# A change to a kernel

A Trainium2 kernel in raw Bass. Each change is traced through the code before it is run; then its result is given, and at the end why.

## The kernel

This version passes the check below. Parts that the changes do not touch are left out, as marked.

~~~python
from contextlib import ExitStack
import numpy as np
import concourse.bass as bass
from concourse import mybir
ALU = mybir.AluOpType
ACT = mybir.ActivationFunctionType
AXX = mybir.AxisListType.X
F32 = mybir.dt.float32
F16 = mybir.dt.float16
BF16 = mybir.dt.bfloat16
P = 128
C = 64
B = 32
HB = B // 2
SIDE = 16
HW = SIDE * SIDE
COLS = HB * HW
TW = 512
TILES = COLS // TW
PADW = SIDE + 1
PADI = PADW * PADW
# ... lines 22 to 26 left out
E = 16
HID = 128
SEG = [(0, 7), (7, 7), (14, 2)]
XSCALE = 2.0 ** 10
LAYOUT = {
# ... lines 32 to 35 left out
    "rest": dict(dw1_w=9, dw1_s=1, dw1_b=1, f1_w1=256, f1_s1=1, f1_b1=1, f1_w2=256, f1_s2=1, f1_b2=1,
                 center=128, mean=128, pair=128, fold=128, group16=128, fc1=32, ln_g=32, ln_b=32, fc2=128,
# ... lines 38 to 43 left out
class StageSemaphores:
    def __init__(self, nc, prefix):
        self.nc, self.prefix, self.made = nc, prefix, []
    def __call__(self, name):
        self.made.append(self.nc.alloc_semaphore(f"{self.prefix}_{name}"))
        return self.made[-1]
    def __enter__(self):
        return self
    def __exit__(self, *_):
        self.nc.clear_and_free_semaphores(self.made)
        self.nc.all_engine_barrier()
class Mem:
    pass
def tile_of(ap, t):
    return ap[:, bass.ds(t * TW, TW)]
# ... lines 59 to 62 left out
def conv_ffn_stage(nc, m, layer, out, stats=None):
# ... lines 64 to 67 left out
    with ExitStack() as c:
        def sb(name, shape, dt=F32):
            return c.enter_context(nc.sbuf_tensor(f"L{layer}_{name}", shape, dt))
        sem = c.enter_context(StageSemaphores(nc, f"L{layer}"))
# ... lines 72 to 82 left out
        down_done, branch_ready, out_ready, stat_ready = (sem("down_done"), sem("branch_ready"),
                                                          sem("out_ready"), sem("stat_ready"))
        block = c.enter_context(nc.Block())
        if layer == 0:
            @block.sync
            def _(sp):
                xd = m.x.rearrange("(h g b) c n -> g h c b n", h=2, b=4)
                for g in range(4):
                    if g == 0:
                        sp.dma_start(m.chunk["conv0"][:], m.dram["conv0"]).then_inc(m.conv0_landed, 16)
                    for h in range(2):
                        sp.dma_start(xin[C * h:C * h + C, g * 1024:(g + 1) * 1024].rearrange(
                            "p (b n) -> p b n", b=4), xd[g, h]).then_inc(x_landed[g], 16)
                for name, s in (("attn", m.attn_landed), ("rest", m.rest_landed)):
                    sp.dma_start(m.chunk[name][:], m.dram[name]).then_inc(s, 16)
                sp.dma_start(m.w12[:], m.dram["w12"]).then_inc(m.moe_landed, 16)
                sp.dma_start(m.w3[:], m.dram["w3"]).then_inc(m.moe_landed, 16)
        @block.gpsimd
        def _(pool):
            if layer == 0:
                pool.memset(m.xpad[:], 0.0).then_inc(pad_zeroed, 1)
                pool.wait_ge(pad_zeroed, 1)
                for g in range(4):
                    pool.wait_ge(x_landed[g], 32)
                    for a in range(2):
                        pool.tensor_copy(padded(m.xpad, 2 * g + a, 0, 0),
                                         xin[:, (2 * g + a) * TW:(2 * g + a + 1) * TW].rearrange(
                                             "p (a r c) -> p a r c", a=2, r=SIDE)).then_inc(pad_ready, 1)
        @block.tensor
        def _(pe):
# ... lines 113 to 139 left out
        def _(act):
# ... lines 141 to 165 left out
        def _(dve):
# ... lines 167 to 176 left out
                dve.tensor_scalar(diag[:, q, :], p["ident"], taps[:, q:q + 1], None, ALU.mult)\
# ... lines 178 to 199 left out
def attention_stage(nc, m, x2):
# ... lines 201 to 205 left out
    with ExitStack() as c:
        def sb(name, shape, dt=F32):
            return c.enter_context(nc.sbuf_tensor(f"att_{name}", shape, dt))
        sem = c.enter_context(StageSemaphores(nc, "att"))
# ... lines 210 to 212 left out
        bias = sb("bias", [P, 1])
# ... lines 214 to 231 left out
        block = c.enter_context(nc.Block())
        bank = m.bank
# ... lines 234 to 237 left out
        def _(pool):
            pool.sem_inc(s["out_ready"], 1)
# ... lines 240 to 261 left out
        def _(pe):
# ... lines 263 to 340 left out
        def _(act):
# ... lines 342 to 366 left out
            def turned(i, n):
                act.wait_ge(s["qt_done"], U * i + n + 2)
                act.wait_ge(s["y_done"], U * i + n + 1)
                act.activation(qt[:, n % 2, :], bank[5][:, 0:P], ACT.Copy).then_inc(s["qt_ready"], 1)
# ... lines 371 to 381 left out
            with act.Fori(0, TILES // 2) as i:
# ... lines 383 to 402 left out
                for j, (u0, nu) in enumerate(chunks):
                    act.wait_ge(s["proj_done"], 5 * i + j + 1)
                    act.activation(proj[:, u0 * P:(u0 + nu) * P], bank[proj_bank[j]][:, 0:nu * P], ACT.Identity,
                                   bias=bias[:, 0:1]).then_inc(s["proj_ready"], 1)
        @block.vector
        def _(dve):
# ... lines 409 to 413 left out
            dve.tensor_tensor(inv_sc[:], sc[:, 2, :], sc[:, 3, :], ALU.add).then_inc(s["inv_ready"], 1)
# ... lines 415 to 420 left out
            dve.tensor_scalar(floor[:], inv_sc[:], 1e-6, None, ALU.mult).then_inc(s["inv_ready"], 1)
# ... lines 422 to 431 left out
                dve.tensor_tensor(b[:, 0], kps, over3(pos[:]), ALU.add).then_inc(s["inv_ready"], 1)
# ... lines 433 to 505 left out
def weight_scale_stage(nc, m):
    p = m.par
    with ExitStack() as c:
        sem = c.enter_context(StageSemaphores(nc, "ws"))
        top = c.enter_context(nc.sbuf_tensor("ws_top", [P, 4], F32))
        ones = c.enter_context(nc.sbuf_tensor("ws_ones", [1, P], F32))
        step, turned, spread = sem("step"), sem("turned"), sem("spread")
        block = c.enter_context(nc.Block())
        @block.tensor
        def _(pe):
            pe.wait_ge(step, 3)
            pe.transpose(m.bank[0][0:1, 0:P], top[:, 1:2], p["ident"]).then_inc(turned, 1)
            pe.wait_ge(step, 5)
            pe.matmul(m.bank[1][:, 0:1], ones[:], top[0:1, 3:4], start=True, stop=True).then_inc(spread, 1)
        @block.vector
        def _(dve):
# ... lines 522 to 540 left out
def whiten_stage(nc, m):
    p = m.par
    with ExitStack() as c:
        def sb(name, shape, dt=F32):
            return c.enter_context(nc.sbuf_tensor(f"wh_{name}", shape, dt))
        sem = c.enter_context(StageSemaphores(nc, "wh"))
# ... lines 547 to 564 left out
        ga, bias = sb("ga", [P, HB]), sb("bias", [P, HB])
# ... lines 566 to 572 left out
        block = c.enter_context(nc.Block())
        bank = m.bank
        @block.tensor
        def _(pe):
# ... lines 577 to 631 left out
        def _(act):
# ... lines 633 to 653 left out
        def _(dve):
# ... lines 655 to 661 left out
            dve.sem_inc(s["out_ready"], 4)
            for n in range(HB):
                ins = dve.bn_aggr(mv[:, n, :], m.stats[:, n, :])
# ... lines 665 to 684 left out
            dve.tensor_reduce(sums[:, 1:2], xv[:], AXX, ALU.add).then_inc(s["sums_ready"], 1)
# ... lines 686 to 731 left out
            link(dve.scalar_tensor_tensor(sigma[:], p["ident"], 1.0 / (B * HW), sigma[:], ALU.mult, ALU.add))
            link(dve.tensor_tensor(pw[:, 3, :], sigma[:], p["ident"], ALU.mult))
            dve.tensor_reduce(sums[:, 2:3], pw[:, 3, :], AXX, ALU.add).then_inc(s["trace_in"], 1)
# ... lines 735 to 738 left out
            dve.scalar_tensor_tensor(pw[:, 0, :], p["ident"], -0.5, pw[:, 3, :], ALU.mult, ALU.add)\
# ... lines 740 to 750 left out
            link(dve.tensor_tensor(bias[:], gate[:], b[:], ALU.mult))
            dve.wait_ge(s["wb_done"], 1)
            link(dve.tensor_tensor(bias[:], bias[:], bank[0][:, 0:HB], ALU.add))
            dve.sem_inc(s["b_ready"], 1)
            def matrix(n, k):
                dve.tensor_scalar(mat[:, k, :], wP[:], a[:, bass.ds(n, 1)], None, ALU.mult).then_inc(s["scaled"], 1)
                dve.wait_ge(s["scaled"], n + 1)
                dve.scalar_tensor_tensor(mat[:, k, :], p["ident"], ga[:, bass.ds(n, 1)], mat[:, k, :],
                                         ALU.mult, ALU.add).then_inc(s["mat_ready"], 1)
            dve.wait_ge(s["wp_ready"], 1)
            with dve.Fori(0, HB // 4) as i:
                for k in range(4):
                    dve.wait_ge(s["app_done"], 4 * i + 1)
                    matrix(4 * i + k, k)
                for k in range(4):
                    n = 4 * i + k
                    dve.wait_ge(s["app_done"], n + 2)
# ... lines 768 to 773 stand in the diff
    with ExitStack() as c:
# ... lines 775 to 781 stand in the diff
        ex = sb("ex", [P, 2, 2, TW])
        tot, f = sb("tot", [P, 2, 4]), sb("f", [P, 4, 4])
# ... lines 784 to 977 stand in the diff
    CH = STEPS * HB
    SC = 2.0 ** 12
    with ExitStack() as c:
        def sb(name, shape, dt=F32):
# ... lines 982 to 987 stand in the diff
        vs, rest = sb("vs", [P, 3, P]), sb("rest", [P, 3, P])
        vp = [sb(f"v{k}", [P, 3, P], BF16) for k in range(3)]
        gates, ig, cell, hc, tc = (sb("gates", [P, 3, HB]), sb("ig", [P, HB]), sb("cell", [P, HB]),
                                   sb("hc", [P, HB]), sb("tc", [P, HB]))
        og = sb("og", [P, HB])
        h1, h2 = sb("h1", [P, HB], F16), sb("h2", [P, HB], F16)
        names = ("split_step w_step u_ready centred sq_ready var_done std_ready inv_ready xn_ready zeros warm z_done "
                 "gates_ready ig_ready cell_ready tc_ready og_ready h1_ready h32_ready h2_ready hc_ready "
                 "out_ready").split()
        sem = c.enter_context(StageSemaphores(nc, "ls"))
        s = {n: sem(n) for n in names}
        block = c.enter_context(nc.Block())
        bank = m.bank
        xn_bt = xn[:, 0:COLS].rearrange("p (t b) -> p b t", b=HB)
        hs_bt = hs[:].rearrange("p (t b) -> p b t", b=HB)
        xa_bt = m.xa[:].rearrange("p (b t) -> p b t", b=HB)
        @block.tensor
        def _(pe):
            pe.sem_inc(s["var_done"], 1)
            with pe.Fori(0, TILES // 4) as i:
                for k in range(4):
                    pe.wait_ge(s["xn_ready"], 4 * i + 1)
                    pe.matmul(bank[k][:], p["center"], tile_of(m.xa, 4 * i + k), start=True, stop=True)\
                      .then_inc(s["centred"], 1)
                for k in range(4):
                    pe.wait_ge(s["sq_ready"], 4 * i + k + 1)
                    pe.matmul(bank[4 + k][:], p["mean"], sq[:, k, :], start=True, stop=True)\
                      .then_inc(s["var_done"], 1)
            def prepare(chunk, b, part):
                if part == 0:
                    pe.matmul(bank[b][:, 0:3 * CH], bias[0:3, :], p["gate_sel"][0:3, :], start=True, stop=False,
# ... lines 1019 to 1023 left out
            pe.wait_ge(s["xn_ready"], TILES + 1)
# ... lines 1025 to 1048 left out
        def _(act):
            act.activation(std[:, 0, 0:1], p["ident"][:, 0:1], ACT.Sqrt).then_inc(s["warm"], 1)
            act.wait_ge(s["warm"], 1)
            with act.Fori(0, TILES // 4) as i:
                for k in range(4):
                    act.wait_ge(s["centred"], 4 * i + k + 1)
                    act.wait_ge(s["var_done"], 4 * i + 1)
                    act.activation(sq[:, k, :], bank[k][:], ACT.Square).then_inc(s["sq_ready"], 1)
                for k in range(4):
                    act.wait_ge(s["var_done"], 4 * i + k + 2)
                    act.wait_ge(s["xn_ready"], 4 * i + 1)
                    act.activation(std[:, k, :], bank[4 + k][:], ACT.Sqrt, bias=m.eps5[:, 0:1])\
                       .then_inc(s["std_ready"], 1)
            act.wait_ge(s["xn_ready"], TILES + 1)
            act.activation(std[:, 0, 0:1], p["ident"][:, 0:1], ACT.Tanh).then_inc(s["warm"], 1)
            with act.Fori(0, HW // (2 * STEPS)) as i:
                for b in range(2):
                    for q in range(STEPS):
                        t = 2 * STEPS * i + STEPS * b + q
                        act.wait_ge(s["z_done"], t + 1)
                        act.activation(gates[:], bank[b][:, 3 * q * HB:3 * (q + 1) * HB].rearrange(
                            "p (g b) -> p g b", g=3), ACT.Tanh).then_inc(s["gates_ready"], 1)
                        act.wait_ge(s["cell_ready"], t + 1)
# ... lines 1072 to 1079 stand in the diff
            pool.wait_ge(s["split_step"], 2)
            pool.tensor_tensor(m.wp[1][:], scaled, m.wp[0][:], ALU.subtract).then_inc(s["split_step"], 1)
        @block.vector
        def _(dve):
            dve.sem_inc(s["xn_ready"], 1)
            count = [0]
            def link(ins):
                count[0] += 1
                ins.then_inc(s["w_step"], 1)
# ... lines 1089 to 1093 left out
            link(dve.tensor_scalar(bias[0:3, :], p["lstm_b"][0:3, :], p["lstm_half"][0:3, :], None, ALU.mult))
# ... lines 1095 to 1099 left out
            dve.memset(xn[:, COLS:COLS + CH], 0.0)
# ... lines 1101 to 1108 left out
            with dve.Fori(0, TILES // 4) as i:
                for k in range(4):
                    t = 4 * i + k
                    dve.wait_ge(s["std_ready"], t + 1)
                    dve.reciprocal(std[:, k, :], std[:, k, :]).then_inc(s["inv_ready"], 1)
                    dve.wait_ge(s["inv_ready"], t + 1)
                    dve.tensor_tensor(xn_bt[:, bass.ds(2 * t, 2), :], bank[k][:].rearrange("p (b t) -> p b t", b=2),
                                      std[:, k, :].rearrange("p (b t) -> p b t", b=2), ALU.mult)\
                       .then_inc(s["xn_ready"], 1)
            with dve.Fori(0, HW // (2 * STEPS)) as i:
                for b in range(2):
# ... lines 1120 to 1141 left out
                    dve.scalar_tensor_tensor(x, hs_bt[:, :, bass.ds(t0, STEPS)], 1.0 / SC, x, ALU.mult, ALU.add)\
                       .then_inc(s["out_ready"], 1)
def sigmoid_attention_stage(nc, m):
    p = m.par
    with ExitStack() as c:
        def sb(name, shape, dt=F32):
            return c.enter_context(nc.sbuf_tensor(f"sg_{name}", shape, dt))
        sem = c.enter_context(StageSemaphores(nc, "sg"))
        sq, std, xn = sb("sq", [P, 2, TW]), sb("std", [P, 2, TW]), sb("xn", [P, 2, TW])
# ... lines 1151 to 1155 left out
        s = {n: sem(n) for n in names}
        block = c.enter_context(nc.Block())
        bank = m.bank
        SB = (6, 7, 3)
        @block.tensor
        def _(pe):
# ... lines 1162 to 1167 left out
                    pe.matmul(bank[k][:], p["center"], tile_of(m.xa, 2 * i + k), start=True, stop=True)\
# ... lines 1169 to 1208 left out
        def _(act):
# ... lines 1210 to 1234 left out
        def _(dve):
            dve.sem_inc(s["xt_ready"], 1)
            dve.sem_inc(s["out_ready"], 1)
            dve.memset(qz[:], 0.0).then_inc(s["zeroed"], 1)
            with dve.Fori(0, TILES // 2) as i:
                for k in range(2):
                    t = 2 * i + k
                    dve.wait_ge(s["std_ready"], t + 1)
                    dve.reciprocal(std[:, k, :], std[:, k, :]).then_inc(s["inv_ready"], 1)
                    dve.wait_ge(s["inv_ready"], t + 1)
                    dve.tensor_tensor(xn[:, k, :], bank[k][:], std[:, k, :], ALU.mult).then_inc(s["xn_ready"], 1)
                for k in range(2):
                    t = 2 * i + k
                    dve.wait_ge(s["xt_done"], t + 1)
                    dve.wait_ge(s["v_done"], 4 * t + 1)
                    dve.tensor_copy(xt[:], bank[5][:]).then_inc(s["xt_ready"], 1)
                    dve.wait_ge(s["v_done"], 4 * t + 5)
                    x = tile_of(m.xa, t)
                    dve.tensor_tensor(x, bank[k][:], x, ALU.add).then_inc(s["out_ready"], 1)
def route_stage(nc, m):
    p = m.par
    G = TILES * 4 * 2
    with ExitStack() as c:
        def sb(name, shape, dt=F32):
            return c.enter_context(nc.sbuf_tensor(f"ro_{name}", shape, dt))
        sem = c.enter_context(StageSemaphores(nc, "ro"))
        sq, std, xn = sb("sq", [P, 2, TW]), sb("std", [P, 2, TW]), sb("xn", [P, 2, TW])
# ... lines 1262 to 1270 left out
        block = c.enter_context(nc.Block())
        bank = m.bank
        @block.tensor
        def _(pe):
# ... lines 1275 to 1278 left out
                    pe.matmul(bank[k][:], p["center"], tile_of(m.xa, 2 * i + k), start=True, stop=True)\
# ... lines 1280 to 1301 left out
        def _(act):
            act.activation(std[:, 0, 0:1], p["ident"][:, 0:1], ACT.Sqrt).then_inc(s["warm"], 1)
            act.wait_ge(s["warm"], 1)
            with act.Fori(0, TILES // 2) as i:
                for k in range(2):
                    act.wait_ge(s["centred"], 2 * i + k + 1)
                    act.activation(sq[:, k, :], bank[k][:], ACT.Square).then_inc(s["sq_ready"], 1)
                for k in range(2):
                    act.wait_ge(s["var_done"], 2 * i + k + 1)
                    act.activation(std[:, k, :], bank[2 + k][:], ACT.Sqrt, bias=m.eps5[:, 0:1])\
                       .then_inc(s["std_ready"], 1)
            act.wait_ge(s["exp_in"], 1)
            act.activation(e[:], lg[:], ACT.Exp).then_inc(s["e_ready"], 1)
            for t in range(TILES):
                act.wait_ge(s["dt_done"], t + 1)
                act.activation(dt[:, t, :], bank[6 + t % 2][0:2 * E, :], ACT.Copy).then_inc(s["dt_ready"], 1)
        @block.sync
        def _(sp):
            for t in range(TILES):
                sp.wait_ge(s["dt_ready"], t + 1)
                sp.dma_start(m.route[:, :, t, :].rearrange("h e n -> (h e) n"), dt[:, t, :])\
                  .then_inc(s["stored"], 16)
            sp.wait_ge(s["stored"], 16 * TILES)
        @block.vector
        def _(dve):
            dve.sem_inc(s["lg_ready"], 1)
            dve.sem_inc(s["xn_ready"], 1)
# ... lines 1329 to 1335 left out
                    dve.tensor_tensor(xn[:, k, :], bank[k][:], std[:, k, :], ALU.mult).then_inc(s["xn_ready"], 1)
# ... lines 1337 to 1380 left out
def expert_stage(nc, m):
    p = m.par
    with ExitStack() as c:
        def sb(name, shape, dt=F32):
            return c.enter_context(nc.sbuf_tensor(f"ex_{name}", shape, dt))
        sem = c.enter_context(StageSemaphores(nc, "ex"))
# ... lines 1387 to 1389 left out
        s = {n: sem(n) for n in ("warm", "up1_done", "up2_done", "gated_ready", "hid_ready", "down_done",
                                 "part_ready", "acc_ready")}
        d_landed = [sem(f"d_landed{k}") for k in range(2)]
        stored = [sem(f"stored{k}") for k in range(2)]
        block = c.enter_context(nc.Block())
        bank = m.bank
        N = 2 * E
        @block.sync
        def _(sp):
# ... lines 1399 to 1422 left out
        def _(pool):
            pool.sem_inc(s["acc_ready"], 2)
            with pool.Fori(0, TILES // 2) as i:
                for k in range(2):
                    t = 2 * i + k
                    pool.wait_ge(stored[k], 32 * i + 1)
                    for e in range(E):
                        pool.wait_ge(s["part_ready"], E * t + e + 3)
                        if e:
                            pool.wait_ge(s["acc_ready"], E * t + e + 2)
                        pool.tensor_tensor(acc[:, k, :], part[:, e % 2, :],
                                           acc[:, k, :] if e else tile_of(m.xa, t), ALU.add)\
                            .then_inc(s["acc_ready"], 1)
        @block.tensor
        def _(pe):
# ... lines 1438 to 1447 left out
            def down(t, n):
                e, h = n // 2, n % 2
                pe.wait_ge(s["hid_ready"], N * t + n + 3)
                if h == 0:
                    pe.wait_ge(s["part_ready"], E * t + e + 1)
# ... lines 1453 to 1462 left out
        def _(act):
            act.sem_inc(s["gated_ready"], 2)
            act.activation(gated[:, 0, 0:1], p["ident"][:, 0:1], ACT.Silu).then_inc(s["warm"], 1)
            act.wait_ge(s["warm"], 1)
            with act.Fori(0, TILES // 2) as i:
                for k in range(2):
                    for n in range(N):
                        r = N * (2 * i + k) + n
                        act.wait_ge(s["up1_done"], r + 1)
                        act.wait_ge(s["hid_ready"], r + 1)
                        act.activation(gated[:, n % 2, :], bank[n % 2][:], ACT.Silu, scale=m.unscale[:, 0:1])\
                           .then_inc(s["gated_ready"], 1)
        @block.vector
        def _(dve):
            dve.sem_inc(s["hid_ready"], 2)
            dve.sem_inc(s["part_ready"], 2)
            with dve.Fori(0, TILES // 2) as i:
                for k in range(2):
# ... lines 1481 to 1488 left out
                    def gather(e):
                        dve.wait_ge(s["down_done"], N * t + 2 * e + 3)
                        dve.wait_ge(s["acc_ready"], E * t + e + 1)
# ... lines 1492 to 1510 left out
def build(nc, x, dram, out):
    m = Mem()
    m.x, m.dram, m.out = x, dram, out
    with ExitStack() as c:
        m.chunk = {n: c.enter_context(nc.sbuf_tensor(f"par_{n}", [P, widths(n)], F32)) for n in LAYOUT}
        m.w12 = c.enter_context(nc.sbuf_tensor("w12", [P, 2 * E * HID], F32))
        m.w3 = c.enter_context(nc.sbuf_tensor("w3", [P, E * C], F32))
        m.xpad = c.enter_context(nc.sbuf_tensor("xpad", [P, (HB + 1) * PADI + 2 * PADW + 2], F32))
        m.xa = c.enter_context(nc.sbuf_tensor("xa", [P, COLS], F32))
        m.bank = [c.enter_context(nc.psum_tensor(f"bank{k}", [P, TW], F32)) for k in range(8)]
# ... lines 1521 to 1524 left out
        m.par = param_views(m)
        m.eps5 = m.par["eps5"]
        conv_ffn_stage(nc, m, 0, m.xa)
        attention_stage(nc, m, m.xa)
        m.stats = c.enter_context(nc.sbuf_tensor("stats", [P, HB, 6], F32))
        m.wrange = c.enter_context(nc.sbuf_tensor("wrange", [P, 2], F32))
        m.wscale = c.enter_context(nc.sbuf_tensor("wscale", [P, 1], F32))
        m.unscale = c.enter_context(nc.sbuf_tensor("unscale", [P, 1], F32))
# ... lines 1533 to 1538 stand in the diff
        sigmoid_attention_stage(nc, m)
        m.route = nc.dram_tensor("route", (2, E, TILES, TW), F32, kind="Internal").ap()
        m.xs = [c.enter_context(nc.sbuf_tensor(f"xs{h}", [P, COLS], F16)) for h in range(2)]
        route_stage(nc, m)
        expert_stage(nc, m)
def both(w, cols=None):
# ... lines 1545 to 1550 left out
def rows(v):
    return np.ascontiguousarray(np.broadcast_to(v[None, :], (P, v.size)))
# ... lines 1553 to 1566 left out
def lay_out(v):
# ... lines 1568 to 1621 left out
    q["b_x_row"] = rows(np.tile(v["L2_attn_b_x"], 2))
    q["w_slice"] = heads8(v["L2_attn_W_slice"].T)
    q["b_slice"] = np.tile(v["L2_attn_b_slice"], 8)[:, None]
# ... lines 1625 to 1668 left out
~~~

## The check

Each version is built for the chip and then run in the instruction-level simulator with its race detector on. The run must end, and the outputs must be finite and agree with the reference within bounds. A version can fail by a data race, a semaphore race, a deadlock, NaN or inf, wrong values, a read of memory that it has not written, or a refusal by the build. The simulator fills memory that was never written with NaN and refuses most reads of bytes that still belong to an earlier tile. The race detector takes semaphore waits and drains, with what follows from them, as order. Queue order serves between TensorE's matmuls and transposes, except in the row-tile case below; on another engine it does not order a compute instruction's write after an earlier compute instruction's read, whatever the distance. It also counts as data races, when nothing orders them, two engines on one PSUM bank and 32-partition quadrant, reads included; two matmuls from different row tiles of one tiling mode into one bank and quadrant; and two Pool instructions in which different Q7 cores both read or both write the same 16 partitions, the cores being counted from each operand's start partition. A wait on an engine's compute instruction covers its earlier compute instructions. Most reads of SBUF or PSUM bytes last written under another tensor's name are refused, padding included.

## Change 1, to the kernel above

~~~diff
--- before.py
+++ after.py
@@ -768,6 +768,51 @@
                     x = m.xa[:, bass.ds(n * HW, HW)]
                     dve.scalar_tensor_tensor(x, bank[k + 1][:, 0:HW], bias[:, bass.ds(n, 1)], x, ALU.add, ALU.add)\
                        .then_inc(s["out_ready"], 1)
+def layer_norm_stage(nc, m, prefix, out_tile):
+    p = m.par
+    with ExitStack() as c:
+        sem = c.enter_context(StageSemaphores(nc, prefix))
+        sq = c.enter_context(nc.sbuf_tensor(f"{prefix}_sq", [P, 4, TW], F32))
+        std = c.enter_context(nc.sbuf_tensor(f"{prefix}_std", [P, 4, TW], F32))
+        s = {n: sem(n) for n in ("warm", "centred", "sq_ready", "var_done", "std_ready", "inv_ready", "xn_ready")}
+        block = c.enter_context(nc.Block())
+        bank = m.bank
+        @block.tensor
+        def _(pe):
+            with pe.Fori(0, TILES // 4) as i:
+                for k in range(4):
+                    pe.wait_ge(s["xn_ready"], 4 * i + k + 1)
+                    pe.matmul(bank[k][:], p["center"], tile_of(m.xa, 4 * i + k), start=True, stop=True)\
+                      .then_inc(s["centred"], 1)
+                for k in range(4):
+                    pe.wait_ge(s["sq_ready"], 4 * i + k + 1)
+                    pe.matmul(bank[4 + k][:], p["mean"], sq[:, k, :], start=True, stop=True)\
+                      .then_inc(s["var_done"], 1)
+        @block.scalar
+        def _(act):
+            act.activation(std[:, 0, 0:1], p["ident"][:, 0:1], ACT.Sqrt).then_inc(s["warm"], 1)
+            act.wait_ge(s["warm"], 1)
+            with act.Fori(0, TILES // 4) as i:
+                for k in range(4):
+                    act.wait_ge(s["centred"], 4 * i + k + 1)
+                    act.activation(sq[:, k, :], bank[k][:], ACT.Square).then_inc(s["sq_ready"], 1)
+                for k in range(4):
+                    act.wait_ge(s["var_done"], 4 * i + k + 1)
+                    act.wait_ge(s["xn_ready"], 4 * i + k + 1)
+                    act.activation(std[:, k, :], bank[4 + k][:], ACT.Sqrt, bias=m.eps5[:, 0:1])\
+                       .then_inc(s["std_ready"], 1)
+        @block.vector
+        def _(dve):
+            dve.sem_inc(s["xn_ready"], 1)
+            with dve.Fori(0, TILES // 4) as i:
+                for k in range(4):
+                    t = 4 * i + k
+                    dve.wait_ge(s["std_ready"], t + 1)
+                    dve.reciprocal(std[:, k, :], std[:, k, :]).then_inc(s["inv_ready"], 1)
+                    dve.wait_ge(s["inv_ready"], t + 1)
+                    dve.tensor_tensor(out_tile(t), bank[k][:].rearrange("p (b t) -> p b t", b=2),
+                                      std[:, k, :].rearrange("p (b t) -> p b t", b=2), ALU.mult)\
+                       .then_inc(s["xn_ready"], 1)
 def slice_attention_stage(nc, m):
     p = m.par
     LOG_NEG_LOG_EPS = float(np.log(-np.log(np.float32(1e-6)), dtype=np.float32))
@@ -775,7 +820,7 @@
         def sb(name, shape, dt=F32):
             return c.enter_context(nc.sbuf_tensor(f"sl_{name}", shape, dt))
         b_slice = sb("b_slice", [P, 1])
-        sq, std, xn = sb("sq", [P, 2, TW]), sb("std", [P, 2, TW]), sb("xn", [P, 2, TW])
+        x = sb("x", [P, 2, TW])
         xps = sb("xps", [P, 2, TW])
         clip, logit = sb("clip", [P, 2, TW]), sb("logit", [P, 2, TW])
         negmax = sb("negmax", [P, 2, 2])
@@ -784,194 +829,236 @@
         xpt = sb("xpt", [P, 2, 4, 2 * P])
         et = sb("et", [P, 2, TW])
         gtm, bm = sb("gtm", [P, 4, P]), sb("bm", [P, 4, P])
-        names = ("bs_ready centred sq_ready var_done std_ready inv_ready xn_ready xp_done xps_ready lt_done "
-                 "clip1 clip2 clip3 logit_ready max_ready negmax_ready ex_ready xpt_done xpt_ready et_done "
-                 "et_ready gt_done gtm_ready b_done f_step bm_ready o_done out_ready warm").split()
+        names = ("x_ready bs_ready xp_done xps_ready lt_done clip1 clip2 inv_temp logit_ready max_ready negmax_ready "
+                 "ex_ready xpt_done xpt_ready et_done et_ready gt_done gtm_ready b_done f_step bm_ready o_done "
+                 "out_ready").split()
         sem = c.enter_context(StageSemaphores(nc, "sl"))
         s = {n: sem(n) for n in names}
         block = c.enter_context(nc.Block())
         bank = m.bank
-        XP, LG, TM = (4, 7), (2, 0), (3, 1)
+        XP, XT, TM, LG, ET, GT, OB = bank[0], bank[1], bank[2], bank[3:5], bank[5], bank[6], bank[7]
+        def run(engine, step):
+            step(-1, 1, True, False)
+            with engine.Fori(0, TILES // 2 - 1) as i:
+                for k in range(2):
+                    step(2 * i + k, k, True, True)
+            step(TILES - 2, 0, True, True)
+            step(TILES - 1, 1, False, True)
         @block.tensor
         def _(pe):
-            pe.sem_inc(s["xpt_done"], 1)
-            pe.sem_inc(s["gt_done"], 1)
-            pe.sem_inc(s["o_done"], 1)
-            pe.sem_inc(s["lt_done"], 1)
-            with pe.Fori(0, TILES // 2) as i:
-                pe.wait_ge(s["out_ready"], 2 * i + 1)
-                pe.wait_ge(s["logit_ready"], 4 * i + 1)
-                for k in range(2):
-                    pe.matmul(bank[k][:], p["center"], tile_of(m.xa, 2 * i + k), start=True, stop=True)\
-                      .then_inc(s["centred"], 1)
-                for k in range(2):
-                    pe.wait_ge(s["sq_ready"], 2 * i + k + 1)
-                    pe.matmul(bank[2 + k][:], p["mean"], sq[:, k, :], start=True, stop=True)\
-                      .then_inc(s["var_done"], 1)
-                for k in range(2):
-                    t = 2 * i + k
-                    pe.wait_ge(s["xn_ready"], 2 * i + 2)
-                    for h in range(2):
-                        pe.wait_ge(s["xps_ready"], 2 * t + 1)
-                        pe.wait_ge(s["gtm_ready"], 2 * i + 1)
-                        pe.wait_ge(s["bm_ready"], 2 * i + 1)
-                        pe.matmul(bank[XP[h]][:], p["w_x"][:, h * P:(h + 1) * P], xn[:, k, :],
-                                  start=True, stop=True).then_inc(s["xp_done"], 1)
-                    pe.wait_ge(s["xpt_ready"], 2 * t + 1)
-                    pe.wait_ge(s["et_ready"], 4 * i + 1)
+            def step(t, k, first, second):
+                u = t + 1
+                def x_of(q, n=1):
+                    return x[:, 1 - k, q * P:(q + n) * P]
+                def project(h):
+                    pe.wait_ge(s["x_ready"], u + 1)
+                    pe.wait_ge(s["xps_ready"], 2 * u + h + 1)
+                    pe.matmul(XP[:], p["w_x"][:, h * P:(h + 1) * P], x_of(0, 4), start=True, stop=True)\
+                      .then_inc(s["xp_done"], 1)
+                def project_by_token(j):
+                    pe.wait_ge(s["xpt_ready"], 2 * u + j + 1)
+                    for q in range(2):
+                        mm = pe.matmul(XT[:, q * 2 * P:(q + 1) * 2 * P], x_of(2 * j + q), p["w_x"],
+                                       start=True, stop=True)
+                    mm.then_inc(s["xpt_done"], 1)
+                def logits(h):
+                    pe.wait_ge(s["xps_ready"], 2 * u + h + 2)
+                    pe.wait_ge(s["clip1"], 2 * u + h + 1)
+                    pe.wait_ge(s["logit_ready"], 2 * u + h + 1)
+                    pe.matmul(TM[:], p["w_temp"], xps[:, h, :], start=True, stop=True)
+                    pe.matmul(LG[h][:], p["w_slice"], xps[:, h, :], start=True, stop=True)\
+                      .then_inc(s["lt_done"], 1)
+                def turn(h):
+                    pe.wait_ge(s["ex_ready"], 4 * t + 2 * h + 2 + 4)
+                    pe.wait_ge(s["et_ready"], 2 * t + h + 1)
                     for q in range(4):
-                        mm = pe.matmul(bank[5 + q // 2][:, (q % 2) * 2 * P:(q % 2 + 1) * 2 * P],
-                                       xn[:, k, q * P:(q + 1) * P], p["w_x"], start=True, stop=True)
-                        if q % 2:
-                            mm.then_inc(s["xpt_done"], 1)
-                    for h in range(2):
-                        pe.wait_ge(s["xps_ready"], 2 * t + h + 2)
-                        pe.wait_ge(s["logit_ready"], 2 * t + 1)
-                        pe.matmul(bank[TM[h]][:], p["w_temp"], xps[:, h, :], start=True, stop=True)
-                        pe.matmul(bank[LG[h]][:], p["w_slice"], xps[:, h, :], start=True, stop=True)\
-                          .then_inc(s["lt_done"], 1)
-                for k in range(2):
-                    t = 2 * i + k
-                    pe.wait_ge(s["xpt_ready"], 4 * i + 5)
-                    pe.wait_ge(s["et_ready"], 2 * t + 1)
-                    for h in range(2):
-                        pe.wait_ge(s["ex_ready"], 4 * t + 2 * h + 3)
-                        for q in range(4):
-                            mm = pe.transpose(bank[5 + h][:, q * P:(q + 1) * P], ex[:, k, h, q * P:(q + 1) * P],
-                                              p["ident"])
-                        mm.then_inc(s["et_done"], 1)
+                        mm = pe.transpose(ET[:, q * P:(q + 1) * P], ex[:, k, h, q * P:(q + 1) * P], p["ident"])
+                    mm.then_inc(s["et_done"], 1)
+                if first:
+                    project(0)
+                    project_by_token(0)
+                    project(1)
+                if second:
+                    turn(0)
+                if first:
+                    logits(0)
+                if second:
+                    turn(1)
+                if first:
+                    project_by_token(1)
+                if second:
                     pe.wait_ge(s["gtm_ready"], t + 1)
+                    pe.wait_ge(s["xpt_ready"], 2 * t + 3)
                     for h in range(2):
                         pe.wait_ge(s["et_ready"], 2 * t + h + 2)
                         for b in range(2):
                             for q in (2 * b, 2 * b + 1):
-                                mm = pe.matmul(bank[4][:, (2 * h + b) * P:(2 * h + b + 1) * P],
+                                mm = pe.matmul(GT[:, (2 * h + b) * P:(2 * h + b + 1) * P],
                                                xpt[:, k, q, h * P:(h + 1) * P], et[:, h, q * P:(q + 1) * P],
                                                start=(q == 2 * b), stop=(q == 2 * b + 1))
                     mm.then_inc(s["gt_done"], 1)
+                if first:
+                    logits(1)
+                if second:
                     pe.wait_ge(s["gtm_ready"], t + 2)
-                    pe.wait_ge(s["bm_ready"], t + 1)
+                    pe.wait_ge(s["out_ready"], t + 1)
                     for n in range(4):
-                        mm = pe.matmul(bank[7][:, n * P:(n + 1) * P], gtm[:, n, :],
+                        mm = pe.matmul(OB[:, n * P:(n + 1) * P], gtm[:, n, :],
                                        p["w_out"][:, (n // 2) * P:(n // 2 + 1) * P], start=True, stop=True)
                     mm.then_inc(s["b_done"], 1)
                     pe.wait_ge(s["bm_ready"], t + 2)
-                    pe.wait_ge(s["out_ready"], t + 1)
-                    pe.wait_ge(s["logit_ready"], 4 * i + 5)
                     for b in range(2):
                         for h in range(2):
-                            mm = pe.matmul(bank[2][:, b * HW:(b + 1) * HW], bm[:, 2 * h + b, :],
+                            mm = pe.matmul(OB[:, b * HW:(b + 1) * HW], bm[:, 2 * h + b, :],
                                            ex[:, k, h, b * HW:(b + 1) * HW], start=(h == 0), stop=(h == 1))
                     mm.then_inc(s["o_done"], 1)
+            run(pe, step)
         @block.scalar
         def _(act):
-            act.sem_inc(s["ex_ready"], 1)
+            act.sem_inc(s["xps_ready"], 1)
             act.sem_inc(s["et_ready"], 1)
-            act.sem_inc(s["xps_ready"], 1)
-            act.activation(std[:, 0, 0:1], p["ident"][:, 0:1], ACT.Sqrt).then_inc(s["warm"], 1)
-            act.wait_ge(s["warm"], 1)
-            with act.Fori(0, TILES // 2) as i:
-                for k in range(2):
-                    act.wait_ge(s["centred"], 2 * i + k + 1)
-                    act.activation(sq[:, k, :], bank[k][:], ACT.Square).then_inc(s["sq_ready"], 1)
-                for k in range(2):
-                    act.wait_ge(s["var_done"], 2 * i + k + 1)
-                    act.activation(std[:, k, :], bank[2 + k][:], ACT.Sqrt, bias=m.eps5[:, 0:1])\
-                       .then_inc(s["std_ready"], 1)
-                for k in range(2):
-                    t = 2 * i + k
+            act.sem_inc(s["ex_ready"], 4)
+            def step(t, k, first, second):
+                u = t + 1
+                def turned(h):
+                    act.wait_ge(s["et_done"], 2 * t + h + 1)
+                    act.wait_ge(s["gt_done"], t + 2)
+                    act.activation(et[:, h, :], ET[:], ACT.Copy).then_inc(s["et_ready"], 1)
+                def exponentials(h):
+                    act.wait_ge(s["negmax_ready"], 2 * u + h + 1)
+                    act.wait_ge(s["o_done"], u + 1)
+                    for b in range(2):
+                        act.activation(ex[:, 1 - k, h, b * HW:(b + 1) * HW], logit[:, h, b * HW:(b + 1) * HW],
+                                       ACT.Exp, bias=negmax[:, h, b:b + 1],
+                                       accum_out=tot[:, 1 - k, 2 * h + b:2 * h + b + 1]).then_inc(s["ex_ready"], 1)
+                if first:
                     for h in range(2):
-                        act.wait_ge(s["xp_done"], 2 * t + h + 1)
-                        act.wait_ge(s["lt_done"], 2 * t + 1)
-                        act.activation(xps[:, h, :], bank[XP[h]][:], ACT.Identity, bias=p["b_x"][:, 0:1])\
+                        act.wait_ge(s["xp_done"], 2 * u + h + 1)
+                        act.wait_ge(s["lt_done"], 2 * u + h + 1)
+                        act.activation(xps[:, h, :], XP[:], ACT.Identity, bias=p["b_x"][:, 0:1])\
                            .then_inc(s["xps_ready"], 1)
-                    for h in range(2):
-                        act.wait_ge(s["negmax_ready"], 2 * t + h + 1)
-                        act.wait_ge(s["o_done"], 2 * i + 1)
-                        for b in range(2):
-                            act.activation(ex[:, k, h, b * HW:(b + 1) * HW], logit[:, h, b * HW:(b + 1) * HW],
-                                           ACT.Exp, bias=negmax[:, h, b:b + 1],
-                                           accum_out=tot[:, k, 2 * h + b:2 * h + b + 1]).then_inc(s["ex_ready"], 1)
-                for k in range(2):
-                    t = 2 * i + k
-                    for h in range(2):
-                        act.wait_ge(s["et_done"], 2 * t + h + 1)
-                        act.wait_ge(s["gt_done"], t + 1)
-                        act.activation(et[:, h, :], bank[5 + h][:], ACT.Copy).then_inc(s["et_ready"], 1)
+                if second:
+                    turned(0)
+                    turned(1)
+                if first:
+                    exponentials(0)
+                    exponentials(1)
+            run(act, step)
         @block.vector
         def _(dve):
-            dve.sem_inc(s["xpt_ready"], 1)
-            dve.sem_inc(s["bm_ready"], 1)
-            dve.sem_inc(s["gtm_ready"], 1)
-            dve.sem_inc(s["logit_ready"], 1)
-            dve.sem_inc(s["out_ready"], 1)
+            for n, start in (("clip1", 1), ("logit_ready", 2), ("xpt_ready", 1), ("gtm_ready", 1), ("out_ready", 1),
+                             ("bm_ready", 1)):
+                dve.sem_inc(s[n], start)
             dve.tensor_scalar(b_slice[:], p["b_slice"], LOG_NEG_LOG_EPS, None, ALU.subtract).then_inc(s["bs_ready"], 1)
             dve.wait_ge(s["bs_ready"], 1)
-            with dve.Fori(0, TILES // 2) as i:
-                for k in range(2):
-                    t = 2 * i + k
-                    dve.wait_ge(s["std_ready"], t + 1)
-                    dve.reciprocal(std[:, k, :], std[:, k, :]).then_inc(s["inv_ready"], 1)
-                    dve.wait_ge(s["inv_ready"], t + 1)
-                    dve.wait_ge(s["xpt_done"], 4 * i + 1)
-                    dve.tensor_tensor(xn[:, k, :], bank[k][:], std[:, k, :], ALU.mult).then_inc(s["xn_ready"], 1)
-                for k in range(2):
-                    t = 2 * i + k
-                    for j in range(2):
-                        dve.wait_ge(s["xpt_done"], 2 * t + j + 2)
-                        if k == 0:
-                            dve.wait_ge(s["gt_done"], 2 * i + 1)
-                        dve.tensor_tensor(xpt[:, k, 2 * j:2 * j + 2, :],
-                                          bank[5 + j][:].rearrange("p (q n) -> p q n", q=2),
-                                          p["b_x_row"].unsqueeze(1).broadcast_to([P, 2, 2 * P]), ALU.add)\
-                           .then_inc(s["xpt_ready"], 1)
-                    for h in range(2):
-                        n = 2 * t + h
-                        dve.wait_ge(s["lt_done"], n + 2)
-                        dve.tensor_scalar(clip[:, h, :], bank[TM[h]][:], p["b_temp"][:, 0:1], 0.4, ALU.add, ALU.min)\
-                           .then_inc(s["clip1"], 1)
-                        dve.wait_ge(s["clip1"], n + 1)
-                        dve.tensor_scalar(clip[:, h, :], clip[:, h, :], -0.4, 0.5, ALU.max, ALU.add)\
-                           .then_inc(s["clip2"], 1)
-                        dve.wait_ge(s["clip2"], n + 1)
-                        dve.reciprocal(clip[:, h, :], clip[:, h, :]).then_inc(s["clip3"], 1)
-                        dve.wait_ge(s["clip3"], n + 1)
-                        dve.wait_ge(s["ex_ready"], 4 * t + 1)
-                        dve.scalar_tensor_tensor(logit[:, h, :], bank[LG[h]][:], b_slice[:, 0:1], clip[:, h, :],
-                                                 ALU.add, ALU.mult).then_inc(s["logit_ready"], 1)
-                        dve.wait_ge(s["logit_ready"], n + 2)
-                        dve.tensor_reduce(negmax[:, h, :], logit[:, h, :].rearrange("p (b n) -> p b n", b=2),
-                                          AXX, ALU.max).then_inc(s["max_ready"], 1)
-                        dve.wait_ge(s["max_ready"], n + 1)
-                        dve.tensor_scalar(negmax[:, h, :], negmax[:, h, :], -1.0, None, ALU.mult)\
-                           .then_inc(s["negmax_ready"], 1)
-                for k in range(2):
-                    t = 2 * i + k
-                    dve.wait_ge(s["ex_ready"], 4 * t + 5)
-                    dve.reciprocal(f[:, 0, :], tot[:, k, :]).then_inc(s["f_step"], 1)
-                    dve.wait_ge(s["f_step"], 5 * t + 1)
-                    dve.tensor_tensor(f[:, 1, :], tot[:, k, :], f[:, 0, :], ALU.mult).then_inc(s["f_step"], 1)
-                    dve.wait_ge(s["f_step"], 5 * t + 2)
-                    dve.tensor_scalar(f[:, 1, :], f[:, 1, :], 1e-5, None, ALU.add).then_inc(s["f_step"], 1)
-                    dve.wait_ge(s["f_step"], 5 * t + 3)
-                    dve.reciprocal(f[:, 2, :], f[:, 1, :]).then_inc(s["f_step"], 1)
-                    dve.wait_ge(s["f_step"], 5 * t + 4)
-                    dve.tensor_tensor(f[:, 2, :], f[:, 2, :], f[:, 0, :], ALU.mult).then_inc(s["f_step"], 1)
-                    dve.wait_ge(s["f_step"], 5 * t + 5)
-                    dve.tensor_tensor(f[:, 3, :], f[:, 2, :], f[:, 0, :], ALU.mult)
-                    dve.wait_ge(s["gt_done"], t + 2)
-                    dve.tensor_tensor(gtm[:], bank[4][:].rearrange("p (n g) -> p n g", n=4),
+            def step(t, k, first, second):
+                u = t + 1
+                def tokens(j):
+                    dve.wait_ge(s["xpt_done"], 2 * u + j + 1 + 3)
+                    dve.wait_ge(s["gt_done"], u + 1)
+                    dve.tensor_tensor(xpt[:, 1 - k, 2 * j:2 * j + 2, :], XT[:].rearrange("p (q n) -> p q n", q=2),
+                                      p["b_x_row"].unsqueeze(1).broadcast_to([P, 2, 2 * P]), ALU.add)\
+                       .then_inc(s["xpt_ready"], 1)
+                def clips(h):
+                    n = 2 * u + h
+                    dve.wait_ge(s["lt_done"], n + 3)
+                    dve.tensor_scalar(clip[:, h, :], TM[:], p["b_temp"][:, 0:1], 0.4, ALU.add, ALU.min)\
+                       .then_inc(s["clip1"], 1)
+                    if second and h == 0:
+                        normaliser(0)
+                    dve.wait_ge(s["clip1"], n + 2)
+                    dve.tensor_scalar(clip[:, h, :], clip[:, h, :], -0.4, 0.5, ALU.max, ALU.add)\
+                       .then_inc(s["clip2"], 1)
+                    if second and h == 0:
+                        normaliser(1)
+                    dve.wait_ge(s["clip2"], n + 1)
+                    dve.reciprocal(clip[:, h, :], clip[:, h, :]).then_inc(s["inv_temp"], 1)
+                def scaled(h):
+                    n = 2 * u + h
+                    dve.wait_ge(s["inv_temp"], n + 1)
+                    dve.wait_ge(s["ex_ready"], 4 * u + 2 * h + 2)
+                    dve.scalar_tensor_tensor(logit[:, h, :], LG[h][:], b_slice[:, 0:1], clip[:, h, :],
+                                             ALU.add, ALU.mult).then_inc(s["logit_ready"], 1)
+                def largest(h):
+                    n = 2 * u + h
+                    dve.wait_ge(s["logit_ready"], n + 3)
+                    dve.tensor_reduce(negmax[:, h, :], logit[:, h, :].rearrange("p (b n) -> p b n", b=2),
+                                      AXX, ALU.max).then_inc(s["max_ready"], 1)
+                    dve.wait_ge(s["max_ready"], n + 1)
+                    dve.tensor_scalar(negmax[:, h, :], negmax[:, h, :], -1.0, None, ALU.mult)\
+                       .then_inc(s["negmax_ready"], 1)
+                def normaliser(j):
+                    if j:
+                        dve.wait_ge(s["f_step"], 6 * t + j)
+                    else:
+                        dve.wait_ge(s["ex_ready"], 4 * t + 8)
+                    if j == 0:
+                        ins = dve.reciprocal(f[:, 0, :], tot[:, k, :])
+                    elif j == 1:
+                        ins = dve.tensor_tensor(f[:, 1, :], tot[:, k, :], f[:, 0, :], ALU.mult)
+                    elif j == 2:
+                        ins = dve.tensor_scalar(f[:, 1, :], f[:, 1, :], 1e-5, None, ALU.add)
+                    elif j == 3:
+                        ins = dve.reciprocal(f[:, 2, :], f[:, 1, :])
+                    elif j == 4:
+                        ins = dve.tensor_tensor(f[:, 2, :], f[:, 2, :], f[:, 0, :], ALU.mult)
+                    else:
+                        ins = dve.tensor_tensor(f[:, 3, :], f[:, 2, :], f[:, 0, :], ALU.mult)
+                    ins.then_inc(s["f_step"], 1)
+                if first:
+                    tokens(0)
+                    clips(0)
+                elif second:
+                    normaliser(0)
+                    normaliser(1)
+                if second:
+                    normaliser(2)
+                if first:
+                    scaled(0)
+                if second:
+                    normaliser(3)
+                if first:
+                    tokens(1)
+                if second:
+                    normaliser(4)
+                if first:
+                    largest(0)
+                if second:
+                    normaliser(5)
+                    dve.wait_ge(s["gt_done"], t + 3)
+                    dve.wait_ge(s["bm_ready"], t + 1)
+                    dve.tensor_tensor(gtm[:], GT[:].rearrange("p (n g) -> p n g", n=4),
                                       p["headmask"].unsqueeze(1).broadcast_to([P, 4, P]), ALU.mult)\
                        .then_inc(s["gtm_ready"], 1)
+                if first:
+                    clips(1)
+                if second:
                     dve.wait_ge(s["b_done"], t + 1)
-                    dve.wait_ge(s["gtm_ready"], t + 2)
-                    dve.tensor_tensor(bm[:], bank[7][:].rearrange("p (n g) -> p n g", n=4),
+                    dve.wait_ge(s["f_step"], 6 * t + 6)
+                    dve.wait_ge(s["o_done"], t + 2)
+                    dve.tensor_tensor(bm[:], OB[:].rearrange("p (n g) -> p n g", n=4),
                                       f[:, 3, :].unsqueeze(2).broadcast_to([P, 4, P]), ALU.mult)\
                        .then_inc(s["bm_ready"], 1)
-                    dve.wait_ge(s["o_done"], t + 2)
-                    x = tile_of(m.xa, t)
-                    dve.scalar_tensor_tensor(x, bank[2][:], p["b_out"][:, 0:1], x, ALU.add, ALU.add)\
+                if first:
+                    scaled(1)
+                    largest(1)
+                if second:
+                    dve.wait_ge(s["o_done"], t + 3)
+                    xa = tile_of(m.xa, t)
+                    dve.scalar_tensor_tensor(xa, OB[:], p["b_out"][:, 0:1], xa, ALU.add, ALU.add)\
                        .then_inc(s["out_ready"], 1)
+            run(dve, step)
+        @block.gpsimd
+        def _(pool):
+            pool.sem_inc(s["lt_done"], 2)
+            pool.sem_inc(s["gt_done"], 2)
+            pool.sem_inc(s["o_done"], 2)
+            pool.sem_inc(s["xpt_done"], 3)
+            with pool.Fori(0, TILES // 2) as i:
+                for k in range(2):
+                    t = 2 * i + k
+                    pool.wait_ge(s["xpt_done"], 2 * t + 1)
+                    pool.tensor_copy(x[:, k, :], tile_of(m.xn, t)).then_inc(s["x_ready"], 1)
 def lstm_stage(nc, m):
     p = m.par
     STEPS = 8
@@ -982,6 +1069,7 @@
             return c.enter_context(nc.sbuf_tensor(f"ls_{name}", shape, dt))
         xn = sb("xn", [P, COLS + CH])
         hs = sb("hs", [P, COLS])
+        wscaled = sb("wscaled", [P, 2 * E * HID])
         sq, std = sb("sq", [P, 4, TW]), sb("std", [P, 4, TW])
         u = sb("u", [P, 3, P])
         bias = sb("bias", [P, P])
@@ -1072,8 +1160,7 @@
                         act.activation(tc[:], cell[:], ACT.Tanh).then_inc(s["tc_ready"], 1)
         @block.gpsimd
         def _(pool):
-            n = 2 * E * HID
-            scaled = m.xpad[:, 0:n]
+            scaled = wscaled[:]
             pool.tensor_scalar(scaled, m.w12[:], m.wscale[:, 0:1], None, ALU.mult).then_inc(s["split_step"], 1)
             pool.wait_ge(s["split_step"], 1)
             pool.tensor_copy(m.wp[0][:], scaled).then_inc(s["split_step"], 1)
@@ -1533,6 +1620,10 @@
         conv_ffn_stage(nc, m, 1, m.xa, m.stats)
         weight_scale_stage(nc, m)
         whiten_stage(nc, m)
+        m.xn = m.xpad[:, 0:COLS]
+        def normed(t):
+            return tile_of(m.xn, t).rearrange("p (b t) -> p b t", b=2)
+        layer_norm_stage(nc, m, "ln2", normed)
         slice_attention_stage(nc, m)
         m.wp = [c.enter_context(nc.sbuf_tensor(f"wp{q}", [P, 2 * E * HID], F16)) for q in range(2)]
         lstm_stage(nc, m)
~~~

### Trace

1. The hunks in order.
   - `layer_norm_stage` is new: `sq` and `std` [P,4,TW], PSUM banks 0–7, and seven semaphores including `xn_ready`.
   - `slice_attention_stage` drops its own normalisation. It gains `x` [P,2,TW], new bank names XP…OB on banks 0–7, and a skewed `run`/`step` on PE, ACT and DVE. A new Pool block copies `m.xn` into `x`.
   - `lstm_stage` gains `wscaled` [P,4096] in place of `m.xpad[:, 0:n]`.
   - `build` sets `m.xn = m.xpad[:, 0:COLS]` and calls `layer_norm_stage(nc, m, "ln2", normed)` before the slice stage.

2. Sizes. COLS = 16·256 = 4096 and TILES = 8. `xpad` has 17·289 + 36 = 4949 columns, so the view of 4096 columns fits.
   - `sq` and `std` add 8 KiB each, only during ln2. Dropping three [P,2,TW] buffers and adding one makes the slice stage smaller.
   - `wscaled` adds 16 KiB in the LSTM stage. The printed large items there are xpad 19796, xa, w12, hs and wscaled at 16384 each, xn 16896, w3 4096, wp 16384 and sq+std 16384 bytes. Their sum is 139092 bytes, against about 208 KiB usable per the Trainium skill's SBUF page. The parameter widths are partly left out, so the total cannot be closed exactly, but about 70 KiB remain for them and the small tiles.

3. Operand legality. In ln2, PE writes PSUM, ACT and DVE read PSUM with one PSUM tensor input each, and the DVE output is SBUF. In the slice stage, Pool reads `m.xn` and writes `x`, both SBUF, so the rule that GpSimd cannot touch PSUM is kept. Every matmul output is at most 512 fp32 columns, one bank. No refusal is visible here.

4. ln2 semaphores. The whole stage is printed. `xn_ready` is raised by `dve.sem_inc(s["xn_ready"], 1)` once, and then by one per finished tile, after `dve.tensor_tensor(out_tile(t), ...)`. After n finished tiles it stands at n+1. No Pool or SP block adds to it.

5. PE, trip i = 0, first inner loop: `pe.wait_ge(s["xn_ready"], 4 * i + k + 1)`.
   - k=0 waits for 1, which the initial increment meets. The centring matmul into bank 0 runs and `centred` = 1.
   - k=1 waits for 2, which needs tile 0 finished on DVE.
   
   Question: can DVE finish tile 0 before PE issues the k=1 centring matmul?

6. Following tile 0 backwards.
   - DVE, t=0: `dve.wait_ge(s["std_ready"], t + 1)` needs `std_ready` ≥ 1.
   - `std_ready` comes only from ACT's second inner loop. Its first instruction there sits behind `act.wait_ge(s["var_done"], 4 * i + k + 1)`, that is `var_done` ≥ 1.
   - `var_done` comes only from PE's second inner loop, `pe.matmul(bank[4 + k][:], p["mean"], ...)`. That loop lies after all four centring matmuls in PE's stream.
   - PE stands at the k=1 wait in the first inner loop, so it never reaches the mean matmul.

7. ACT agrees independently. In its first loop k=0 waits `centred` ≥ 1, squares bank 0 and sets `sq_ready` = 1. At k=1 `act.wait_ge(s["centred"], 4 * i + k + 1)` needs 2, and `centred` stays at 1. ACT therefore never enters its square-root loop.
   - The frozen state is: PE at `xn_ready` ≥ 2 with value 1, ACT at `centred` ≥ 2 with value 1, DVE at `std_ready` ≥ 1 with value 0. All three wait on each other.

8. Possible escape: could the wait be met by a later queue item or by reordering? The Trainium skill's TensorE page allows only LDWEIGHTS to be pulled ahead, with MATMULs staying in program order, and the sequencer waits are in the stream. A mean matmul cannot pass the blocked wait. The warm-up `ACT.Sqrt` increments `warm`, not `std_ready`. The cycle therefore holds.

9. Contrast with the constant in the kept LSTM code: there PE waits `xn_ready` ≥ `4 * i + 1` for every k, so all four centring matmuls of a trip are allowed once the earlier four tiles are done. In ln2 the count 4i+k+1 asks for the tile just before, in the same trip. For bank reuse, tile 4(i−1)+k needs only 4i+k−2, so the extra three are what closes the cycle. ACT's use of `4 * i + k + 1` before `std[:, k, :]` alone would be satisfiable, since tile k−1's std is issued before it.

10. Slice stage, briefly.
    - Pool waits `xpt_done` ≥ 2t+1 with a start of 3. For t=2 this is 5 = 3+2, which means tile 0's two token projections are done, and `project(1)` precedes the second of them on PE. The reuse of `x[:, 0]` closes.
    - `project(h)` waits `xps_ready` ≥ 2u+h+1 with a start of 1, so XP has been drained by the previous half.
    - `project_by_token(j)` waits `xpt_ready` ≥ 2u+j+1 with a start of 1, and the same holds for XT.
    - `logits(h)` waits `clip1` ≥ 2u+h+1 with a start of 1 for TM, and `logit_ready` ≥ 2u+h+1 with a start of 2 for LG[h]. For u=1, h=0 the latter needs 3 = 2+1, the previous use of LG[0].
    - `turn(0)` at t=0 needs `ex_ready` ≥ 6 = 4 + 2, both exponentials of half 0.
    - OB is guarded by `out_ready` ≥ t+1, `b_done`, `bm_ready` ≥ t+2 and `o_done` ≥ t+3 in turn.

    No fault appears in these counts.

11. LSTM hunk. `wscaled` is written whole by the Pool `tensor_scalar` before `pool.wait_ge(s["split_step"], 1)` and the copy that reads it. The later subtract waits on 2. That closes.

12. Weighing. The slice rewrite comes after ln2 and is never reached. The first fault met is in `layer_norm_stage`, trip 0, k=1: PE waits for a normalised tile 0 whose variance matmul lies behind that same wait. It does not depend on timing, so every schedule stops there. The forecast is a deadlock.

Verdict before the run: it deadlocks (chance of passing: 2 in 100).

### Result

The version deadlocked.

~~~text
DeadlockException: Deadlock detected!
simulate(): machine quiescent with 7 timeline(s) still parked — deadlock:
  Core 0: DVE waits for ACT, ACT waits for PE, PE waits for DVE.
  The program has branches, so an instruction said to be still to come may never run.
  Core 0: DVE is stuck at I-2815 (Reciprocal, kernel.py:811): ln2_std_ready (Sem108) is 0 and must be >= 1. ACT I-2790 (Activation, kernel.py:802) would add 1, but comes 6 instructions after I-2779, where ACT is stuck; 3 more instructions would add to it.
  Core 0: ACT is stuck at I-2779 (Activation, kernel.py:798): ln2_centred (Sem105) is 1 and must be >= 2. PE I-2720 (Matmult, kernel.py:785) adds 1 on each pass of its loop, and PE is stuck in that loop at I-7488; 3 more instructions would add to it.
  Core 0: PE is stuck at I-7488 (FusedRegOps, just before kernel.py:785): ln2_xn_ready (Sem110) is 1 and must be >= 2. DVE I-2817 (TensorTensor, kernel.py:813) would add 1, but comes 2 instructions after I-2815, where DVE is stuck; 3 more instructions would add to it.
  Core 0: PL is stuck at I-2874 (EventSemaphore, just before kernel.py:53): barrier_Pool_Activation_PE_DVE_SP_gather (Sem96) is 1 and must be >= 4. SP I-2884 (Drain) would add 1, but comes 1 instruction after I-2872, where SP is stuck; 46 more instructions would add to it.
  Core 0: SP is stuck at I-2872 (EventSemaphore): barrier_Pool_Activation_PE_DVE_SP_release (Sem97) is 0 and must be >= 1. PL I-2875 (EventSemaphore, just before kernel.py:53) would add 4, but comes 1 instruction after I-2874, where PL is stuck;
~~~

## Trying a fix

Steps 5 to 7 and 9 found it: PE waits for ln2_xn_ready >= 2 at 1, ACT for ln2_centred >= 2 at 1, DVE for ln2_std_ready >= 1 at 0. The centring wait must ask only for earlier trips' tiles, 4 * i + 1.

~~~diff
--- before.py
+++ after.py
@@ -782,5 +782,5 @@
             with pe.Fori(0, TILES // 4) as i:
                 for k in range(4):
-                    pe.wait_ge(s["xn_ready"], 4 * i + k + 1)
+                    pe.wait_ge(s["xn_ready"], 4 * i + 1)
                     pe.matmul(bank[k][:], p["center"], tile_of(m.xa, 4 * i + k), start=True, stop=True)\
                       .then_inc(s["centred"], 1)
~~~

Trip 0 centres four tiles on the initial 1; trip 1 waits for 5, after DVE has read banks 0 to 3. Later DVE increments follow the counted ones, so none races. ACT's 4 * i + k + 1 needs only the preceding tile, whose std is already issued. sq reuse is covered by var_done. The remaining risk is the slice stage, never yet run; its printed counts close, which favours a pass. Chance of passing: 86 in 100.

The patched version passed the check.

The run confirms the centring wait as the fault; it was not run on a chip. This cures the cycle, with more order than bank reuse needs. "must ask only for earlier trips' tiles, 4 * i + 1" holds as to the trips, but from trip 1 on 4i+k−2 would also do by the counts. The two counts differ for k below 3. ACT's kept `4 * i + k + 1` is three above what reuse of `std` needs. No run tested the slice or LSTM hunk alone.

## Why change 1 failed

A wait may ask only for work that does not lie behind it. The code's semaphore counts in ln2 break that rule, and the message shows the cycle. Before the change, the slice stage centred its tiles behind `out_ready` ≥ `2 * i + 1` and `logit_ready` ≥ `4 * i + 1`, counts that earlier trips supply. A chip would hang too (not run): the Trainium skill's page on hangs lists unsatisfiable semaphore waits as a cause.

The trace in hindsight. The forecast was right. Step 6 decided it, and step 7's frozen values are those of the message. Step 9's margin of three also recounts: with a start of 1 the bank needs 4i+k−2. Deciding steps 5, 6 and 7 hold. Step 9's "in the same trip" holds only for k ≥ 1: at k=0 the wait asks for the last tile of the previous trip, or at i=0 for none. Step 2's space total rests partly on parameter widths that are left out. The patched version passed the same check with the slice and LSTM hunks unchanged, which settles for the check the open space question and the slice counts of step 10.

To carry over. When an engine issues a batch of tiles and finishing any of them needs an instruction behind the batch, check that the semaphore's starting count covers the waits of the whole first batch, and that earlier batches supply those of each later one. A wait of `4 * i + k + 1` in such a batch of four, where finishing any tile needs an instruction behind the batch, needs a start of 4, while a start of 1 fits the passing LSTM's `4 * i + 1`.
